# A change to a kernel

A Trainium2 kernel in raw Bass. Each change is traced through the code before it is run; then its result is given, and at the end why.

## The inputs

From the reference program:

~~~python
kernel_name = 'mk_vit_tower_postln_d4_tok_img1024_r4_0de6cd'
~~~

The reference program's inputs, by name, type and shape:

~~~text
x: float32 [32, 3, 96, 96]
L0_tok_W: float32 [256, 768]
L0_tok_b: float32 [256]
L0_tok_cls_token: float32 [1, 1, 256]
L0_tok_pos_embedding: float32 [1, 37, 256]
L0_attn_Wq: float32 [256, 256]
L0_attn_Wk: float32 [256, 256]
L0_attn_Wv: float32 [256, 256]
L0_attn_Wout: float32 [256, 256]
L0_attn_bout: float32 [256]
L0_ffn_Wr: float32 [256, 8]
L0_ffn_Wg: float32 [8, 256, 512]
L0_ffn_Wu: float32 [8, 256, 512]
L0_ffn_Wd: float32 [8, 512, 256]
L1_attn_splat_positions: float32 [64, 256]
L1_attn_splat_log_scales: float32 [64]
L1_attn_splat_amplitudes: float32 [64]
L1_attn_Wv: float32 [256, 256]
L1_attn_Wo: float32 [256, 256]
L1_ffn_w_gate: float32 [16, 256]
L1_ffn_w1_e: float32 [16, 128, 256]
L1_ffn_w3_e: float32 [16, 128, 256]
L1_ffn_w2_e: float32 [16, 256, 128]
L1_ffn_w1_s: float32 [256, 256]
L1_ffn_w3_s: float32 [256, 256]
L1_ffn_w2_s: float32 [256, 256]
L2_attn_Wq: float32 [256, 256]
L2_attn_Wk: float32 [256, 256]
L2_attn_Wv: float32 [256, 256]
L2_attn_Wf1: float32 [256, 32]
L2_attn_Wf2: float32 [32, 512]
L2_attn_Wg1: float32 [256, 32]
L2_attn_Wg2: float32 [32, 256]
L2_attn_Wo: float32 [256, 256]
L2_attn_norm_w: float32 [256]
L2_ffn_w_gate: int32 [768, 256]
L2_ffn_w_up: int32 [768, 256]
L2_ffn_w_down: int32 [256, 768]
L3_attn_Wqkv_w: float32 [768, 256]
L3_attn_Wqkv_b: float32 [768]
L3_attn_conv_w: float32 [256, 256, 3]
L3_attn_conv_b: float32 [256]
L3_attn_out_w: float32 [256, 256]
L3_attn_out_b: float32 [256]
L3_ffn_r1_w: float32 [128, 262]
L3_ffn_r1_b: float32 [128]
L3_ffn_r2_w: float32 [32, 128]
L3_ffn_w_up: float32 [32, 1024, 256]
L3_ffn_w_down: float32 [32, 256, 512]
L3_ffn_a_up: float32 [16, 256, 256]
L3_ffn_a_down: float32 [16, 256, 128]
~~~

## The kernel

This version passes the check below. Parts that the changes do not touch are left out, as marked.

~~~python
from contextlib import ExitStack
import numpy as np
import concourse.bass as bass
from concourse import mybir
F32 = mybir.dt.float32
I32 = mybir.dt.int32
U32 = mybir.dt.uint32
ALU = mybir.AluOpType
ACT = mybir.ActivationFunctionType
AX = mybir.AxisListType.X
P = 128
B = 32
T = 37
SP = 64
D = 256
KD = D // P
NG = 4
GI = B // NG
GN = GI * T
NT = B * T
# ... lines 21 to 31 left out
NJ = sum(b * n for _, b, n, _ in BLOCKS) + T % 2
NR = sum(max(0, min(b, T - c)) for _, b, _, _ in BLOCKS for c in range(b, T, 2 * b)) + T
LN_EPS = 1e-5
CONST = {}
def build_constants():
# ... lines 37 to 54 left out
    both = lambda f: np.stack([valid & f(*x) for x in lefts], 1)
    parts["left"] = both(lambda lv, j, c: (t > j) & (t < c))
    parts["pick_left"] = both(lambda lv, j, c: t == j)
    parts["right"] = np.stack([valid & (t >= c) & (t <= t_) for lv, t_, c in rights], 1)
    parts["pick_right"] = np.stack([valid & (t == t_) for lv, t_, c in rights], 1)
    parts["head_mean"] = (r[:, None] // 32 == r[None, :] // 32) / 32.0
    parts["pair_mask"] = mask
    parts["head_rows"] = r[:, None] // HD == np.arange(8)[None, :]
    parts["pair_rows"] = r[:, None] // SP == np.arange(2 * HD)[None, :] // HD
    parts["not_before"] = -1.0 * (r[:, None] >= r[None, :])
    parts["slot_base"] = np.broadcast_to(SP * np.arange(32), (P, 32))
    parts["tail"] = np.stack([r < B * T % P, -3.0 * (r >= B * T % P)], 1)
    parts["tril4"] = np.broadcast_to((np.arange(4)[None, :] < np.arange(4)[:, None]).reshape(1, 16), (P, 16))
    at = 0
    out = []
    for name, a in parts.items():
        a = np.asarray(a, np.float32)
# ... lines 72 to 74 left out
    return np.ascontiguousarray(np.concatenate(out, 1))
CONSTS = build_constants()
def bcast(ap, at, n):
    dims = list(ap.ap)
    return bass.AP(ap.tensor, ap.offset, dims[:at + 1] + [[0, n]] + dims[at + 1:])
def tower(nc, inp, out, scratch):
    ctx = ExitStack()
    with ctx:
        def sb(name, shape, dt=F32):
            return ctx.enter_context(nc.sbuf_tensor(name, shape, dt))
        def sem(name):
            return ctx.enter_context(nc.semaphore(name))
        hP = sb("hP", [P, KD, B, SP])
        acc = sb("acc", [P, KD, NT])
        xc = sb("xc", [P, KD, NT])
        rs = sb("rs", [P, NT])
        aT = sb("aT", [P, KD, B, CP])
        ring = sb("ring", [P, 2, RING])
        cst = sb("cst", [P, CONSTS.shape[1]])
        wA = sb("wA", [P, WA])
        arena = sb("arena", [P, AR])
        spare = sb("spare", [P, SPARE])
        zcol = sb("zcol", [P, 1])
        epscol = sb("epscol", [P, 1])
        PS = ctx.enter_context(nc.psum_tensor("PS", [P, 8, 512], F32))
# ... lines 100 to 112 left out
        def hpair(k, p):
            return hP[:, k, 2 * p:2 * p + 2, :].rearrange("q a t -> q (a t)")
# ... lines 115 to 120 left out
        pads_zeroed = sem("pads_zeroed")
# ... lines 122 to 141 left out
        def block_before(eng, n):
            eng.wait_ge(h_ready, NG * (n + 1))
        NH = B // 4
        RES_END = {0: NH, 2: NH + NG, 4: NH + 2 * NG, 6: 2 * NH + 2 * NG}
        def ln_pe(layer):
            pe = nc.tensor
            if layer % 2:
                pe.wait_ge(ffn_acc, FFN_END[layer])
            else:
                pe.wait_ge(res_ready, RES_END[layer])
            for g in range(NG):
                for k in range(KD):
                    mm = pe.matmul(PS[:, g, 0:GN], const("mean"), acc[:, k, g * GN:(g + 1) * GN],
                                   start=(k == 0), stop=(k == KD - 1))
                mm.then_inc(mean_ready, 1)
            for g in range(NG):
                pe.wait_ge(sq_ready, NG * layer + g + 1)
                for k in range(KD):
                    mm = pe.matmul(PS[:, NG + g, 0:GN], const("mean"), acc[:, k, g * GN:(g + 1) * GN],
                                   start=(k == 0), stop=(k == KD - 1))
                mm.then_inc(var_ready, 1)
        def ln_dve(layer):
            v = nc.vector
            for g in range(NG):
                n = NG * layer + g + 1
                sl = slice(g * GN, (g + 1) * GN)
                v.wait_ge(mean_ready, n)
                v.tensor_tensor(xc[:, :, sl], acc[:, :, sl], bcast(PS[:, g, 0:GN], 0, KD),
                                ALU.subtract).then_inc(xc_ready, 1)
            for g in range(NG):
                n = NG * layer + g + 1
                sl = slice(g * GN, (g + 1) * GN)
                v.wait_ge(xc_ready, n)
                v.wait_ge(rstd_ready, n)
                for k in range(KD):
                    ins = v.tensor_tensor(hgroup(k, g), compact(xc[:, k, sl]), compact(rs[:, sl]), ALU.mult)
                ins.then_inc(h_ready, 1)
        def ln_act(layer):
            a = nc.scalar
            for g in range(NG):
                n = NG * layer + g + 1
                sl = slice(g * GN, (g + 1) * GN)
                a.wait_ge(xc_ready, n)
                a.activation(acc[:, :, sl], xc[:, :, sl], ACT.Square).then_inc(sq_ready, 1)
            for g in range(NG):
                n = NG * layer + g + 1
                sl = slice(g * GN, (g + 1) * GN)
                a.wait_ge(var_ready, n)
                ins = a.activation(rs[:, sl], PS[:, NG + g, 0:GN], ACT.Ln, bias=epscol[:, 0:1])
            act_then(ins)
            for g in range(NG):
                sl = slice(g * GN, (g + 1) * GN)
                a.activation(rs[:, sl], rs[:, sl], ACT.Exp, scale=-0.5).then_inc(rstd_ready, 1)
        def per(ap, n):
            return bass.AP(ap.tensor, ap.offset, list(ap.ap) + [[0, n]])
        def start_sync():
            nc.sync.dma_start(cst[:, :], inp["consts"]).then_inc(cst_loaded, 16)
        def start_pool():
            pool = nc.gpsimd
            pool.memset(hP[:, :, :, :], 0.0).then_inc(pads_zeroed, 1)
# ... lines 202 to 212 stand in the diff
        tok_side = tw(2 * (T + 2)).rearrange("q (k n) -> q k n", k=2)
        tok_pos = arena[:, 4 * 6 * GT:4 * 6 * GT + 2 * T].rearrange("q (k n) -> q k n", k=2)
        tok_x = arena[:, 0:4 * 6 * GT].rearrange("q (g k n) -> q g k n", g=4, k=6)
        x_loaded = [sem(f"x_loaded{g}") for g in range(NG)]
        tok_ready = sem("tok_ready")
        def tok_sync():
            sp = nc.sync
            sp.dma_start(wA[:, 0:6 * D + 2 * (T + 2)], inp["tok_w"]).then_inc(wA_loaded, 16)
            for g in range(NG):
                sp.dma_start(tok_x[:, g].rearrange("q k n -> q (k n)"), inp["patches"][g]).then_inc(x_loaded[g], 16)
# ... lines 223 to 258 left out
        def project_dve(bias):
            v = nc.vector
            for g in range(NG):
                proj_count["n"] += 1
                v.wait_ge(proj_ready, proj_count["n"])
                for c in range(KD):
                    ins = v.scalar_tensor_tensor(out=compact(acc[:, c, g * GN:(g + 1) * GN]),
# ... lines 266 to 268 left out
        HN = 4 * T
        ma = carve(arena, AR)
        q_s = ma(2 * NT).rearrange("q (c n) -> q c n", c=2)
# ... lines 272 to 311 left out
        CHUNK, CHUNK_BANK, CHUNK_PREV, CHUNK_READ = {}, {}, {}, {}
        for m in range(2):
# ... lines 314 to 323 left out
            for (kind, j), bank in zip(keys, banks):
# ... lines 325 to 327 left out
                CHUNK_BANK[key] = bank
                CHUNK_PREV[key] = last.get(bank)
                last[bank] = key
# ... lines 331 to 334 left out
                else:
                    CHUNK_READ[key] = (heads_read, 1 + sum(s is heads_read for s, _ in CHUNK_READ.values()))
        PROLOGUE_LAST = {4: ("v", 1), 5: ("k", 2), 6: ("q", 2)}
        def await_read(eng, m, kind, j):
            s, n = CHUNK_READ[m, kind, j]
            eng.wait_ge(s, n)
        def await_keys(eng, m, j):
            eng.wait_ge(keys_spread, m * NH + j + 1)
# ... lines 343 to 355 left out
        def attention_pe(m, wq, wk, wv, wo, conv):
# ... lines 357 to 361 left out
            def heads(kind, j, w):
                bank = begin(kind, j)
# ... lines 364 to 368 left out
            def value_rows(j):
                bank = begin("v", j)
# ... lines 371 to 377 left out
            def convolve(j):
                bank = begin("c", j)
# ... lines 380 to 387 left out
            def project(j):
                bank = begin("o", j)
# ... lines 390 to 467 left out
        def attention_act(m, bias):
# ... lines 469 to 472 left out
            def evacuate_turned(n):
# ... lines 474 to 476 left out
                src = PS[:, 4:6, :].rearrange("q b (m i t) -> q (b m) i t", m=4, i=2)
                a.activation(pt_s, src[:, :, :, 0:T], ACT.Copy).then_inc(pt_ready, 1)
            def evacuate_heads(kind, j):
                key = (m, kind, j)
                a.wait_ge(chunk_ready, CHUNK[key] + 1)
                src = PS[:, CHUNK_BANK[key], 0:2 * HN].rearrange("q (c i t) -> q c i t", c=2, i=4)
# ... lines 483 to 489 left out
                if bias is None:
                    a.activation(dst, src, ACT.Identity, bias=zcol[:, 0:1], scale=scale).then_inc(heads_read, 1)
                else:
                    a.activation(dst[:, 0], src[:, 0], ACT.Identity, bias=bias[:, b:b + 1], scale=scale)
                    a.activation(dst[:, 1], src[:, 1], ACT.Identity, bias=bias[:, b + 1:b + 2],
# ... lines 495 to 526 left out
        def attention_dve(m, vbias, obias):
            v = nc.vector
            def shift(n):
                src = PS[:, 2 * (n % 2):2 * (n % 2) + 2, 0:8 * T].rearrange("q b (h j) -> q b h j", h=8)
# ... lines 531 to 535 left out
                if m:
                    dve_then(v.tensor_tensor(dst.rearrange("q (b h) j -> q b h j", b=2), src,
# ... lines 538 to 540 left out
                else:
                    dve_then(v.tensor_reduce(mx.rearrange("q (b h) -> q b h", b=2), src, AX, ALU.max))
                    v.tensor_tensor(dst.rearrange("q (b h) j -> q b h j", b=2), src,
# ... lines 544 to 565 left out
            def residual(j):
                v.wait_ge(chunk_ready, CHUNK[m, "o", j] + 1)
                for c in range(KD):
                    ins = v.scalar_tensor_tensor(out=acc[:, c, j * HN:(j + 1) * HN].rearrange("q (i t) -> q i t", i=4),
# ... lines 570 to 603 left out
        a0_wv = w0(512).rearrange("q (k n) -> q k n", k=2)
        a0_wo = w0(512).rearrange("q (k n) -> q k n", k=2)
        a0_b = w0(2)
        attn0_loaded = sem("attn0_loaded")
        rows_cleared = sem("rows_cleared")
        def block0_loads():
# ... lines 610 to 616 stand in the diff
            block_before(nc.tensor, 0)
            nc.tensor.wait_ge(attn0_loaded, 16)
            attention_pe(0, a0_wq, a0_wk, a0_wv, a0_wo, None)
            ln_pe(0)
        def block0_act():
            block_before(nc.scalar, 0)
            attention_act(0, None)
            ln_act(0)
        def block0_dve():
            block_before(nc.vector, 0)
            nc.vector.wait_ge(attn0_loaded, 16)
            attention_dve(0, None, a0_b)
            ln_dve(0)
# ... lines 630 to 632 left out
        tmp = fa(4 * GN).rearrange("q (s c n) -> q s c n", s=2, c=2)
        cb = fa(2 * NT).rearrange("q (s n) -> q s n", s=2)
        FA = fa.at
        ffn_up = sem("ffn_up")
        ffn_sg = sem("ffn_sg")
        ffn_hid = sem("ffn_hid")
        ffn_down = sem("ffn_down")
        ffn_out = sem("ffn_out")
        ffn_acc = sem("ffn_acc")
        ring_full = [sem(f"ring_full{i}") for i in range(2)]
# ... lines 643 to 648 stand in the diff
            FFN_STEP[n], FFN_OG[n], FFN_RING[n], FFN_CB[n] = count
            count[0] += e * NG * u
            count[1] += e * NG
            count[2] += e // 2 if w else 0
            count[3] += e // 2 if w else 0
            FFN_END[n] = count[1]
# ... lines 655 to 657 left out
        def ffn_loop(eng, n, body):
            body(0, True)
            if FFN[n][0] > 2:
                with eng.Fori(1, FFN[n][0] // 2) as i:
                    body(i, False)
        def ffn_sync(n, wait_combine):
            sp = nc.sync
            E, U, w, r = FFN[n]
# ... lines 666 to 690 stand in the diff
            S = len(order)
            def body(i, first):
                base = FFN_STEP[n] + i * S
                ogs = FFN_OG[n] + i * 2 * NG
                def out_product(x, step, ogs):
                    s, g, u = order[x]
                    pe.wait_ge(ffn_hid, step + 1)
                    if u == 0 and not (isinstance(ogs, int) and ogs + s * NG + g < 2):
                        pe.wait_ge(ffn_out, ogs + s * NG + g - 1)
                    for c in range(KD):
                        at = u * UNIT + 4 * P + c * P
                        mm = pe.matmul(PS[:, 4 + 2 * (g % 2) + c, 0:GN], ring[:, s, at:at + P], hact[:, x % 2, :],
                                       start=(u == 0), stop=(u == U - 1))
                    mm.then_inc(ffn_down, 1)
                for x, (s, g, u) in enumerate(order):
                    step = base + x
                    if g == 0 and u == 0:
                        if weights_ready:
                            weights_ready(pe)
                        else:
                            pe.wait_ge(ring_full[s], 16 * (FFN_RING[n] + i + 1))
                    if not (isinstance(step, int) and step < 2):
                        pe.wait_ge(ffn_hid, step - 1)
                    for b in range(2):
                        for k in range(KD):
                            at = u * UNIT + (2 * b + k) * P
                            mm = pe.matmul(PS[:, 2 * (x % 2) + b, 0:GN], ring[:, s, at:at + P], hgroup(k, g),
                                           start=(k == 0), stop=(k == KD - 1))
                    mm.then_inc(ffn_up, 1)
                    if x:
# ... lines 721 to 726 stand in the diff
            body.last()
        def ffn_act(n):
            a = nc.scalar
            order = ffn_order(n)
            def body(i, first):
                for x in range(len(order)):
                    step = FFN_STEP[n] + i * len(order) + x
                    a.wait_ge(ffn_up, step + 1)
                    if not (isinstance(step, int) and step < 2):
                        a.wait_ge(ffn_hid, step - 1)
                    a.activation(sg[:, x % 2, :], PS[:, 2 * (x % 2), 0:GN], ACT.Silu).then_inc(ffn_sg, 1)
            ffn_loop(a, n, body)
        def ffn_begin_dve():
            v = nc.vector
# ... lines 741 to 747 stand in the diff
            S = len(order)
            v.wait_ge(acc_begun, (n + 1) // 2)
            def body(i, first):
                def hidden(x):
                    step = FFN_STEP[n] + i * S + x
                    v.wait_ge(ffn_sg, step + 1)
                    if not (isinstance(step, int) and step < 2):
                        v.wait_ge(ffn_down, step - 1)
                    v.tensor_tensor(hact[:, x % 2, :], sg[:, x % 2, :], PS[:, 2 * (x % 2) + 1, 0:GN],
                                    ALU.mult).then_inc(ffn_hid, 1)
                def add_output(s, g, i, peeled):
                    og = FFN_OG[n] + i * 2 * NG + s * NG + g
                    sl = slice(g * GN, (g + 1) * GN)
                    v.wait_ge(ffn_down, FFN_STEP[n] + i * S + (s * NG + g + 1) * U)
                    if not (isinstance(og, int) and og < 2):
                        v.wait_ge(ffn_acc, og - 1)
                    src = PS[:, 4 + 2 * (g % 2):6 + 2 * (g % 2), 0:GN]
                    if r is None:
                        if s:
                            v.wait_ge(ffn_acc, og - 3)
                        v.tensor_tensor(tmp[:, g % 2], src, acc[:, :, sl], ALU.add).then_inc(ffn_out, 1)
# ... lines 769 to 790 stand in the diff
            steps["dve"] += 1
# ... lines 792 to 806 stand in the diff
        gate_loaded = sem("gate_loaded")
        gate_ready = sem("gate_ready")
        gate_shifted = sem("gate_shifted")
        gate_exp = sem("gate_exp")
        comb_ready = sem("comb_ready")
        combT_ready = sem("combT_ready")
        combT_copied = sem("combT_copied")
        comb_stored = sem("comb_stored")
        ga = carve(arena, AR)
        ga(FA)
        g_lg, g_gt, g_eq, g_pre, g_sel, g_rst, g_e, g_c = [ga(256) for _ in range(8)]
        g_m8 = ga(128).rearrange("q (a b) -> q a b", b=8)
        g_room, g_sum, g_rec = ga(64), ga(64), ga(64)
# ... lines 820 to 830 stand in the diff
            pe = nc.tensor
            pe.wait_ge(comb_ready, c + 1)
            for p in range(NP):
                mm = pe.transpose(PS[0:E, p // 4, (p % 4) * P:(p % 4 + 1) * P], tile3(g_c, E)[:, p, :], ident)
            mm.then_inc(combT_ready, 1)
        def combine_dve(c, E):
            v = nc.vector
            v.wait_ge(combT_ready, c + 1)
            src = PS[0:E, 0:4, :].rearrange("q b (a t) -> q (b a) t", t=SP)[:, :, 0:T]
            v.tensor_copy(g_T[0:E].rearrange("q (a t) -> q a t", t=T), src).then_inc(combT_copied, 1)
        def combine_sync(c, E):
            nc.sync.wait_ge(combT_copied, c + 1)
            nc.sync.dma_start(scratch[c, 0:E, :], g_T[0:E]).then_inc(comb_stored, 16)
            nc.sync.wait_ge(comb_stored, 16 * (c + 1))
        g0_w = gate_w[:, 0:16].rearrange("q (k e) -> q k e", k=2)
        g1_w = gate_w[:, 16:48].rearrange("q (k e) -> q k e", k=2)
        def block1_sync():
            nc.sync.dma_start(gate_w[:, :], inp["gates"]).then_inc(gate_loaded, 16)
            ffn_sync(1, lambda sp: combine_sync(0, 8))
        def block1_pe():
            block_before(nc.tensor, 1)
            nc.tensor.wait_ge(gate_loaded, 16)
            logits_pe(g0_w, 8)
            combine_pe(0, 8)
            nc.tensor.wait_ge(combT_copied, 1)
            ffn_pe(1)
            ln_pe(1)
        def block1_act():
            a = nc.scalar
            block_before(a, 1)
            a.wait_ge(gate_shifted, 1)
            a.activation(tile3(g_e, 8), tile3(g_e, 8), ACT.Exp).then_inc(gate_exp, 1)
            ffn_act(1)
            ln_act(1)
        def block1_dve():
            v = nc.vector
            block_before(v, 1)
            ffn_begin_dve()
            v.wait_ge(gate_ready, 1)
            lg, gt, eq, pre, sel, rst, e, c = [tile3(x, 8) for x in (g_lg, g_gt, g_eq, g_pre, g_sel, g_rst, g_e, g_c)]
            dve_then(v.tensor_copy(lg, PS[:, 0, 0:128].rearrange("q (a b) -> q a b", b=8)))
            choose_dve(lg, 16, 8, 2, sel, (g_m8, gt, eq, pre, g_room[:, 0:16]), rst)
            v.tensor_tensor(e, lg, per(g_m8[:, :, 0], 8), ALU.subtract).then_inc(gate_shifted, 1)
            v.wait_ge(gate_exp, 1)
            dve_then(v.tensor_tensor(c, e, sel, ALU.mult))
# ... lines 876 to 879 left out
            ffn_dve(1)
            ln_dve(1)
# ... lines 882 to 889 left out
        sp_sq = s2(2 * NT).rearrange("q (k n) -> q k n", k=2)
        sp_raw = s2(NT)
# ... lines 892 to 918 left out
        def block2_pe():
            pe = nc.tensor
            block_before(pe, 2)
# ... lines 922 to 931 left out
            for p in range(NP):
                if p >= 4:
                    pe.wait_ge(sp_v_evac, p - 3)
                for k in range(KD):
                    mm = pe.matmul(PS[:, 4 + p % 4, 0:D], hpair(k, p), sp_wv[:, k, :], start=(k == 0), stop=(k == 1))
# ... lines 937 to 976 left out
        def block2_act():
            a = nc.scalar
            block_before(a, 2)
# ... lines 980 to 985 left out
            for g in range(NG):
                a.wait_ge(sp_d2_ready, g + 1)
                sl = slice(g * GN, (g + 1) * GN)
                a.activation(sp_raw[0:S2, sl], sp_raw[0:S2, sl], ACT.Exp, scale=sp_col[0:S2, 3:4]).then_inc(sp_exp_ready, 1)
# ... lines 990 to 995 left out
        def block2_dve():
            v = nc.vector
            block_before(v, 2)
# ... lines 999 to 1036 left out
                if p >= 2:
                    v.wait_ge(sp_u_ready, p - 1)
                v.tensor_copy(sp_cb[0:S2, p % 2], per(sp_c[0:S2, 2 * p:2 * p + 2], P)).then_inc(sp_c_ready, 1)
                if p >= 2:
                    out_rows_of(p - 2)
            out_rows_of(NP - 2)
# ... lines 1043 to 1076 stand in the diff
            s4 = g_e.rearrange("q (a b) -> q a b", b=4)
            t1, gs = g_gt[:, 0:64], g_room
            dve_then(v.tensor_tensor(gs, s4[:, :, 0], s4[:, :, 1], ALU.add))
# ... lines 1080 to 1108 stand in the diff
        gs_w1 = w4(2 * M).rearrange("q (k n) -> q k n", k=2)
        gs_nw = w4(2)
        gs_wo = w4(2 * D).rearrange("q (k n) -> q k n", k=2)
        gs_w2 = w4(H8 * M)
        gs_RT = w4(2 * 4 * NR).rearrange("q (i c n) -> q i c n", i=2, c=4)
        gs_R = w4(2 * 4 * NR).rearrange("q (c i n) -> q c i n", i=2, c=4)
# ... lines 1115 to 1119 left out
        gs_q, gs_k = [s4_(2 * NT).rearrange("q (p c i t) -> q p c i t", p=NP, c=2, i=2) for _ in range(2)]
        gs_v = s4_(NP * D).rearrange("q (p n) -> q p n", p=NP)
        gs_lf, gs_s = [s4_(8 * 512).rearrange("q (x n) -> q x n", x=8) for _ in range(2)]
        gs_L = s4_(4 * 512).rearrange("q (s i n) -> q s i n", s=2, i=2)
        gs_qv = s4_(512)
        gs_A = carve(acc[:, :, :].rearrange("q k n -> q (k n)"), KD * NT)(16 * NR).rearrange(
            "q (i b c t) -> q i b c t", i=2, b=4, c=2)
        gs_qx = carve(rs, NT)(2 * 2 * 2 * NR).rearrange("q (s x n) -> q s x n", s=2, x=4)
# ... lines 1128 to 1131 left out
        gs_neg, gs_sum, gs_rec = [sx(8) for _ in range(3)]
        gs_ox = ring[:, 0, 3 * UNIT:3 * UNIT + 4 * NR].rearrange("q (x n) -> q x n", x=4)
        gs_out = ring[:, 1, 3 * UNIT:3 * UNIT + 4 * T].rearrange("q (x t) -> q x t", x=4)
        gs_rms = arena[:, 0:2 * NT].rearrange("q (c n) -> q c n", c=2)
        gs_sq = arena[:, 2 * NT:4 * NT].rearrange("q (c n) -> q c n", c=2)
# ... lines 1137 to 1166 left out
        def half(i):
            return slice(i * SP, (i + 1) * SP)
        def pair_f(x):
            return gs_t12[0:DK, 2 * x:2 * x + 2, :].rearrange("q a t -> q (a t)")
        def block4_pe():
            pe = nc.tensor
            block_before(pe, 4)
            pe.wait_ge(wA_loaded, 48 + 32)
            n = 0
            for g in range(NG):
# ... lines 1177 to 1192 left out
                for p in range(4 * g, 4 * g + 4):
                    if p >= 4:
                        pe.wait_ge(gs_v_evac, p - 3)
                    for k in range(KD):
                        mm = pe.matmul(PS[:, 4 + p % 4, 0:D], hpair(k, p), gs_wv[:, k, :], start=(k == 0),
# ... lines 1198 to 1210 left out
            def left_decays(n):
                pe.wait_ge(gs_lf_ready, n // 4 + 1)
                pe.wait_ge(gs_a, 2 * n)
                for i in range(2):
                    pe.matmul(PS[0:NJ, 4 + i, :], const("left")[half(i)], gs_lf[half(i), n % 8, :], start=True,
                              stop=True).then_inc(gs_zl, 1)
            def slot_rows(n):
                pe.wait_ge(gs_s_ready, n // 4 + 1)
                pe.wait_ge(gs_r, 2 * n)
                for i in range(2):
                    pe.matmul(PS[0:NJ, 2 + i, :], const("pick_left")[half(i)], gs_s[half(i), n % 8, :], start=True,
# ... lines 1222 to 1234 left out
            def right_decays(n):
                if n:
                    pe.wait_ge(gs_lt, 2 * n)
                for c in range(4):
                    for i in range(2):
                        mm = pe.matmul(PS[:, 6 + i, c * NR:(c + 1) * NR], gs_lf[half(i), n % 8, c * P:(c + 1) * P],
                                       const("right")[half(i)], start=True, stop=True, skip_group_check=True)
                        if c == 3:
                            mm.then_inc(gs_zr, 1)
            def slots(p):
# ... lines 1245 to 1249 left out
                for i in range(2):
                    for h in range(H8):
                        e = h % 2
                        mm = pe.matmul(PS[half(e), 2 + i, (h // 2) * NR:(h // 2 + 1) * NR],
# ... lines 1254 to 1351 left out
        def block4_act():
# ... lines 1353 to 1355 left out
            def log_forget(x):
# ... lines 1357 to 1359 left out
                bank = (5 + x) % 4 if x < 4 else 1
# ... lines 1361 to 1388 left out
            for g in range(NG):
                for c in range(KD):
                    x = 2 * g + c
                    a.wait_ge(gs_zg, x + 1)
                    a.activation(agroup(c, g), compact(PS[:, 2 + x % 2, 0:GN]), ACT.Sigmoid).then_inc(gs_gated, 1)
# ... lines 1394 to 1447 left out
            for g in range(NG):
                a.wait_ge(gs_aT, 4 * g + 4)
                sl = slice(g * GN, (g + 1) * GN)
# ... lines 1451 to 1453 left out
            for g in range(NG):
                a.wait_ge(gs_means, g + 1)
                sl = slice(g * GN, (g + 1) * GN)
                ins = a.activation(gs_rms[:, :, sl], PS[:, 2 * g:2 * g + 2, 0:GN], ACT.Ln, bias=epscol[:, 0:1])
            act_then(ins)
            for g in range(NG):
                sl = slice(g * GN, (g + 1) * GN)
                a.activation(gs_rms[:, :, sl], gs_rms[:, :, sl], ACT.Exp, scale=-0.5).then_inc(gs_rstd, 1)
# ... lines 1462 to 1554 left out
        def block4_dve():
# ... lines 1556 to 1558 left out
            def log_forget(x):
# ... lines 1560 to 1562 left out
                bank = (5 + x) % 4 if x < 4 else 1
                v.tensor_scalar(gs_s[:, x % 8, :], PS[:, bank, :], 0.0, None, ALU.min).then_inc(gs_min, 1)
# ... lines 1565 to 1592 left out
            def pairs(q):
                if q:
                    v.wait_ge(gs_o2, q)
                for i in range(2):
                    v.wait_ge(gs_b, 2 * q + i + 1)
                    src = PS[0:NJ, 4 * i:4 * i + 2, 0:4 * NR].rearrange("q b (h t) -> q b h t", h=4)
                    v.tensor_tensor(gs_B[0:NJ, i], src, bcast(bcast(const("pair_mask")[0:NJ, :], 0, 4), 0, 2),
                                    ALU.mult).then_inc(gs_bm, 1)
            def masked(n):
                v.wait_ge(gs_at, 4 * n + 4)
                v.wait_ge(gs_slots, 2 * n)
                for i in range(2):
                    src = PS[0:NJ, 4:8, 2 * i * NR:2 * (i + 1) * NR].rearrange("q b (c t) -> q b c t", c=2)
# ... lines 1606 to 1639 left out
            for g in range(NG):
                v.wait_ge(gs_rstd, g + 1)
                sl = slice(g * GN, (g + 1) * GN)
# ... lines 1643 to 1651 left out
        def block5_sync():
            nc.sync.wait_ge(ffn_down, FFN_STEP[5])
# ... lines 1654 to 1660 left out
        def block5_pe():
            block_before(nc.tensor, 5)
            ffn_pe(5, lambda pe: pe.wait_ge(dequantized, 2))
# ... lines 1664 to 1709 left out
        NTL = len(TILES)
# ... lines 1711 to 1786 left out
        def block7_sync():
            sp = nc.sync
            sp.wait_ge(h_ready, NG * 6)
            sp.dma_start(wA[:, r7_at:r7_end], inp["router"]).then_inc(gate_loaded, 16)
            for dst, row in ((r1m, 0), (r1z, 5)):
                sp.dma_start(dst, inp["router_stats"][row:row + 1, :].broadcast_to([P, P])).then_inc(gate_loaded, 16)
            sp.dma_start(r1s[0:5, :], inp["router_stats"][0:5, :]).then_inc(gate_loaded, 16)
            def expert_up(x, e):
                src = inp["experts"][bass.ds(e, 1)].rearrange("a q n -> q (a n)")
                sp.dma_start(ex_w[x][:, 0:UPW], src[:, 0:UPW]).then_inc(ex_full[x], 16)
            def expert_down(x, e):
                src = inp["experts"][bass.ds(e, 1)].rearrange("a q n -> q (a n)")
                sp.dma_start(ex_w[x][:, UPW:RING], src[:, UPW:RING]).then_inc(ex_down_full[x], 16)
            def adapter(y, K):
                src = inp["ffn3"][bass.ds(K, 1)].rearrange("a q n -> q (a n)")
                sp.dma_start(ad_w[:, y, :], src).then_inc(ad_full[y], 16)
            sp.wait_ge(ffn_down, FFN_STEPS)
# ... lines 1804 to 1808 left out
            sp.wait_ge(res_ready, RES_END[6])
# ... lines 1810 to 1812 left out
            sp.wait_ge(rows_scattered, 16 * 2 * NTL)
            src = inp["rows"].rearrange("(j q) d -> q j d", q=P)
            for x in range(4):
                sp.dma_start(xg[:, 4 * x:4 * x + 4], src[:, 4 * x:4 * x + 4]).then_inc(xg_loaded[x], 16)
            def pair_up(y, K):
                sp.wait_ge(ex_up, K - 1)
                for b in range(2):
                    expert_up(2 * y + b, 2 * K + b)
            def pair_down(y, K):
                sp.wait_ge(ex_down, 2 * K - 2)
# ... lines 1823 to 1826 left out
            def store_rows(y, J):
                sp.wait_ge(ex_out, J + 1)
                sp.dma_start(inp["yrows"][bass.ds(J * P, P), :], ye[:, y, :]).then_inc(ye_stored[y], 16)
# ... lines 1830 to 1841 left out
            for h, tiles in enumerate(HALVES):
                sp.wait_ge(router_dve, ROUTER["out%d" % h])
                full = [i for i, n in tiles if n == P]
                rws = out_rows[full[0] * P:(full[-1] + 1) * P, :].rearrange("(i q) d -> q i d", q=P)
                sp.dma_start(rws, X[:, full[0]:full[-1] + 1]).then_inc(all_stored, 16)
                for i, n in tiles:
                    if n < P:
                        sp.dma_start(out_rows[i * P:i * P + n, :], X[0:n, i, :]).then_inc(all_stored, 16)
            sp.wait_ge(all_stored, 16 * 3)
        def flat(banks, n):
            return [(b, min(512, n - 512 * j)) for j, b in enumerate(banks)]
        def block7_pe():
# ... lines 1854 to 1865 left out
            for g in range(NG):
                sl = slice(g * GN, (g + 1) * GN)
# ... lines 1868 to 1876 left out
            for g in range(NG):
                sl = slice(g * GN, (g + 1) * GN)
                pe.matmul(PS[:, 4 + g, 0:GN], r1s[0:5, :], statT[0:5, sl], start=False, stop=True).then_inc(r_h1p, 1)
# ... lines 1880 to 1953 left out
            def body(i, first):
                for y in range(2):
                    J = 2 * i + y
# ... lines 1957 to 1969 left out
        def block7_act():
# ... lines 1971 to 1992 left out
            def body(i, first):
                for y in range(2):
                    J = 2 * i + y
# ... lines 1996 to 2012 left out
        def block7_pool():
# ... lines 2014 to 2022 left out
            def body(i, first):
                for y in range(2):
                    J = 2 * i + y
                    if not first:
                        po.wait_ge(ad_up, J - 1)
                    src = xe[:, bass.ds(po.snap(J * D) if not first else J * D, D)]
                    po.tensor_copy(ex_x[:, y].rearrange("q k n -> q (k n)"), src).then_inc(ex_x_ready, 1)
# ... lines 2030 to 2041 left out
        def block7_dve():
# ... lines 2043 to 2086 left out
            pr, score, weight, sel, gt, eq, pre, rst, t8, kept, slot, rank = small
# ... lines 2088 to 2105 left out
            S = lambda x: x[0:E7]
# ... lines 2107 to 2123 left out
            before = [PS[:, 5 + j, 0:NTL * E7].rearrange("q (e i) -> q e i", i=NTL) for j in range(2)]
            dve_then(v.tensor_scalar(room7, PS[:, 7, 0:E7], -1.0, float(CAP), ALU.mult, ALU.add))
            v.tensor_tensor(turned(pre), before[1], per(room7, NTL), ALU.is_lt)
            dve_then(v.tensor_tensor(turned(slot), before[1], per(room7, NTL), ALU.min))
            v.tensor_tensor(eq, eq, pre, ALU.mult)
            dve_then(v.tensor_tensor(turned(slot), turned(slot), before[0], ALU.add))
            v.tensor_tensor(slot, slot, bcast(const("slot_base"), 0, NTL), ALU.add)
            dve_then(v.tensor_tensor(turned(kept), turned(eq), marks[:, 0], ALU.add))
            flat2 = lambda x: x.rearrange("q i e -> q (i e)")
            dve_then(v.tensor_tensor_scan(flat2(rank), flat2(rst), flat2(kept), 0.0, ALU.mult, ALU.add))
            v.tensor_reduce(c7[:, 0, :], kept, AX, ALU.add)
            dve_then(v.tensor_tensor(rank, rank, kept, ALU.mult))
            for k in range(2):
                v.scalar_tensor_tensor(out=gt, in0=rank, scalar=k + 1.0, in1=slot, op0=ALU.is_equal, op1=ALU.mult)
                dve_then(v.scalar_tensor_tensor(out=t8, in0=rank, scalar=k + 1.0, in1=weight, op0=ALU.is_equal,
                                                op1=ALU.mult))
                v.tensor_reduce(c7[:, 1 + k, :], gt, AX, ALU.add)
# ... lines 2141 to 2147 left out
            def evacuate(y, J):
                v.wait_ge(ex_down, 2 * J + 2)
                if not isinstance(J, int):
# ... lines 2151 to 2154 left out
            def body(i, first):
                for y in range(2):
                    J = 2 * i + y
                    v.wait_ge(ex_sg_ready, J + 1)
                    if not first:
# ... lines 2160 to 2162 left out
                    if not first:
# ... lines 2164 to 2167 left out
                    if y or not first:
# ... lines 2169 to 2197 left out
        def _(sp):
# ... lines 2199 to 2209 left out
        def _(pool):
# ... lines 2211 to 2217 left out
        def _(pe):
# ... lines 2219 to 2229 left out
        def _(act):
# ... lines 2231 to 2240 left out
        def _(dve):
# ... lines 2242 to 2251 left out
def rows(w):
    k = w.shape[0] // P
    return w.reshape(k, P, w.shape[1]).transpose(1, 0, 2).reshape(P, -1)
def columns(b):
    return b.reshape(-1, P).T
def units(wg, wu, wd):
    e, _, f = wg.shape
    u = f // P
    g = wg.reshape(e, KD, P, u, P).transpose(0, 2, 3, 1, 4).reshape(e, P, u, KD * P)
    p = wu.reshape(e, KD, P, u, P).transpose(0, 2, 3, 1, 4).reshape(e, P, u, KD * P)
    d = wd.reshape(e, u, P, D).transpose(0, 2, 1, 3)
    return np.concatenate([g, p, d], 3).reshape(e, P, u * UNIT)
def lay_out(i):
    t = lambda w: np.swapaxes(w, -1, -2)
    a = {"consts": CONSTS}
    x = i["x"].reshape(NG, GI, 3, 6, 16, 6, 16).transpose(0, 2, 4, 6, 1, 3, 5).reshape(NG, 6, P, -1)
    a["patches"] = x.transpose(0, 2, 1, 3).reshape(NG, P, -1)
    side = np.concatenate([i["L0_tok_pos_embedding"][0], i["L0_tok_b"][None], i["L0_tok_cls_token"][0]])
    a["tok_w"] = np.concatenate([rows(t(i["L0_tok_W"])), rows(t(side))], 1)
    a["attn0"] = np.concatenate([rows(t(i["L0_attn_Wq"])), rows(t(i["L0_attn_Wk"])), rows(t(i["L0_attn_Wv"])), rows(t(i["L0_attn_Wout"])), columns(i["L0_attn_bout"])], 1)
    a["gates"] = np.concatenate([rows(i["L0_ffn_Wr"]), rows(t(i["L1_ffn_w_gate"]))], 1)
    a["ffn0"] = units(i["L0_ffn_Wg"], i["L0_ffn_Wu"], i["L0_ffn_Wd"])
    a["splat"] = np.concatenate([rows(t(i["L1_attn_splat_positions"])), rows(i["L1_attn_Wv"]), rows(i["L1_attn_Wo"])], 1)
# ... lines 2275 to 2283 stand in the diff
    a["slots_2"] = np.concatenate([i["L2_attn_Wf2"], np.pad(i["L2_attn_Wg2"], ((0, 0), (0, D)))], 0)
    a["ffn2"] = units(t(i["L2_ffn_w_gate"])[None], t(i["L2_ffn_w_up"])[None], t(i["L2_ffn_w_down"])[None])[0]
    w, b = i["L3_attn_Wqkv_w"], i["L3_attn_Wqkv_b"]
    conv = i["L3_attn_conv_w"]
    a["attn3"] = np.concatenate(
# ... lines 2289 to 2292 left out
    up = t(i["L3_ffn_w_up"]).reshape(32, KD, P, 1024).transpose(0, 2, 1, 3).reshape(32, P, -1)
    down = t(i["L3_ffn_w_down"]).reshape(32, 4, P, D).transpose(0, 2, 1, 3).reshape(32, P, -1)
    a["experts"] = np.concatenate([up, down], 2)
    r1 = t(i["L3_ffn_r1_w"])
    a["router"] = np.concatenate([rows(r1[0:D]), t(i["L3_ffn_r2_w"]), i["L3_ffn_r1_b"][:, None]], 1)
    a["router_stats"] = r1[D:]
    gate, upper = np.split(t(i["L3_ffn_a_up"]), 2, axis=-1)
    a["ffn3"] = units(gate, upper, t(i["L3_ffn_a_down"]))
    return {k: np.ascontiguousarray(v) for k, v in a.items()}
def kernel(**inputs):
    import concourse.bacc as bacc
    from concourse.bass_utils import run_bass_kernel_spmd
    arrays = {f"in_{k}": v for k, v in lay_out({k: np.asarray(v) for k, v in inputs.items()}).items()}
    nc = bacc.Bacc("TRN2", target_bir_lowering=False, num_devices=1)
    inp = {k[3:]: nc.dram_tensor(k, v.shape, mybir.dt.from_np(v.dtype), kind="ExternalInput").ap()
           for k, v in arrays.items()}
    out = nc.dram_tensor("out", (B, T, D), F32, kind="ExternalOutput").ap()
    scratch = nc.dram_tensor("scratch", (3, 32, NT), F32, kind="Internal").ap()
    for name in ("rows", "yrows"):
        inp[name] = nc.dram_tensor(name, (16 * P, D), F32, kind="Internal").ap()
    tower(nc, inp, out, scratch)
    r = run_bass_kernel_spmd(nc, [arrays], core_ids=[0])
    return r.results[0]["out"]
~~~

## The check

Each version is built for the chip and then run in the instruction-level simulator with its race detector on. The run must end, and the outputs must be finite and agree with the reference within bounds. A version can fail by a data race, a semaphore race, a deadlock, NaN or inf, wrong values, a read of memory that it has not written, or a refusal by the build. The simulator fills memory that was never written with NaN and refuses most reads of bytes that still belong to an earlier tile.

## Change 1, to the kernel above

~~~diff
--- before.py
+++ after.py
@@ -202,11 +202,10 @@
             pool.memset(aT[:, :, :, :], 0.0).then_inc(pads_zeroed, 1)
             pool.memset(zcol[:, :], 0.0).then_inc(pads_zeroed, 1)
             pool.memset(epscol[:, :], LN_EPS).then_inc(pads_zeroed, 1)
-            pool.memset(one_rows[:, :], 1.0).then_inc(pads_zeroed, 1)
             attention_pads_pool()
         def start_engine(eng):
             eng.wait_ge(cst_loaded, 16)
-            eng.wait_ge(pads_zeroed, 5)
+            eng.wait_ge(pads_zeroed, 4)
         GT = GI * (T - 1)
         tw = carve(wA, WA)
         tok_w = tw(6 * D).rearrange("q (k n) -> q k n", k=6)
@@ -610,7 +609,7 @@
             clear = aT[:, :, :, :].rearrange("q k a t -> q (k a t)")[:, 0:8 * D]
             cleared = inp["rows"].rearrange("(x q y) d -> x q (y d)", x=2, q=P)
             nc.sync.dma_start(wA[:, tw.at:w0.at], inp["attn0"]).then_inc(attn0_loaded, 16)
-            nc.sync.wait_ge(pads_zeroed, 5)
+            nc.sync.wait_ge(pads_zeroed, 4)
             for x in range(2):
                 nc.sync.dma_start(cleared[x], clear).then_inc(rows_cleared, 16)
         def block0_pe():
@@ -643,6 +642,7 @@
         cb_full = [sem(f"cb_full{i}") for i in range(2)]
         acc_begun = sem("acc_begun")
         FFN = {1: (8, 4, "ffn0", 0), 3: (18, 1, "ffn1", 1), 5: (2, 3, None, None)}
+        SHARED = {3: 2}
         FFN_STEP, FFN_OG, FFN_RING, FFN_CB, FFN_END = {}, {}, {}, {}, {}
         count = [0, 0, 0, 0]
         for n, (e, u, w, r) in FFN.items():
@@ -666,25 +666,30 @@
             S = 2 * NG * U
             def weights(i, s):
                 if n > 1 or not isinstance(i, int):
-                    before = FFN_STEP[n] if isinstance(i, int) else FFN_STEP[n] + i * S - S + (s + 1) * NG * U
+                    before = FFN_STEP[n] if isinstance(i, int) and i == 0 else FFN_STEP[n] + i * S - S + (s + 1) * NG * U
                     sp.wait_ge(ffn_down, before)
                 src = inp[w][bass.ds(2 * i + s, 1)].rearrange("a q n -> q (a n)")
                 sp.dma_start(ring[:, s, 0:U * UNIT], src).then_inc(ring_full[s], 16)
             def combine(i, s):
                 if not isinstance(i, int):
                     sp.wait_ge(ffn_out, FFN_OG[n] + i * 2 * NG - 2 * NG + (s + 1) * NG)
-                row = scratch[r, bass.ds(2 * i + s, 1), :]
+                row = scratch[r, bass.ds(2 * i + s - SHARED.get(n, 0), 1), :]
                 sp.dma_start(cb[:, s, :], row.broadcast_to([P, NT])).then_inc(cb_full[s], 16)
             for s in range(2):
                 weights(0, s)
+            begun = 1
+            if n in SHARED:
+                begun = 2
+                for s in range(2):
+                    weights(1, s)
             wait_combine(sp)
             for s in range(2):
-                combine(0, s)
-            with sp.Fori(1, E // 2) as i:
+                combine(begun - 1, s)
+            with sp.Fori(begun, E // 2) as i:
                 for s in range(2):
                     weights(i, s)
                     combine(i, s)
-        def ffn_pe(n, weights_ready=None):
+        def ffn_pe(n, weights_ready=None, first_steps_done=None):
             pe = nc.tensor
             U = FFN[n][1]
             order = ffn_order(n)
@@ -721,6 +726,9 @@
                         out_product(x - 1, step - 1, ogs)
                     elif not first:
                         out_product(S - 1, step - 1, ogs - 2 * NG)
+                if first and first_steps_done:
+                    pe.wait_ge(ffn_hid, base + S)
+                    first_steps_done()
                 body.last = lambda: out_product(S - 1, FFN_STEP[n] + FFN[n][0] // 2 * S - 1,
                                                 FFN_END[n] - 2 * NG)
             ffn_loop(pe, n, body)
@@ -741,7 +749,7 @@
             for k in range(KD):
                 ins = v.tensor_copy(acc[:, k, :].rearrange("q (a t) -> q a t", t=T), hP[:, k, :, 0:T])
             ins.then_inc(acc_begun, 1)
-        def ffn_dve(n):
+        def ffn_dve(n, beside=iter(())):
             v = nc.vector
             E, U, w, r = FFN[n]
             order = ffn_order(n)
@@ -769,22 +777,38 @@
                         v.wait_ge(ffn_out, og + 1)
                         v.tensor_copy(acc[:, :, sl], tmp[:, g % 2]).then_inc(ffn_acc, 1)
                         return
+                    if n in SHARED and peeled:
+                        if s and g == 0:
+                            v.wait_ge(cb_full[s], 16 * (FFN_CB[n] + 1))
+                        v.tensor_tensor(acc[:, :, sl], acc[:, :, sl], src, ALU.add).then_inc(ffn_out, 1)
+                        v.wait_ge(ffn_out, og + 1)
+                        v.memset(tmp[:, g % 2, 0, 0:1], 0.0).then_inc(ffn_acc, 1)
+                        return
                     if g == 0:
                         v.wait_ge(cb_full[s], 16 * (FFN_CB[n] + i + 1))
                     v.tensor_tensor(tmp[:, g % 2], src, bcast(cb[:, s, sl], 0, KD), ALU.mult).then_inc(ffn_out, 1)
                     v.wait_ge(ffn_out, og + 1)
                     v.tensor_tensor(acc[:, :, sl], acc[:, :, sl], tmp[:, g % 2], ALU.add).then_inc(ffn_acc, 1)
                 for x, (s, g, u) in enumerate(order):
+                    if first and x < 6:
+                        next(beside, None)
                     hidden(x)
+                    if first and x < 6:
+                        next(beside, None)
                     if u == 0:
                         if x:
                             add_output(*order[x - 1][:2], i, first)
                         elif not first:
                             add_output(1, NG - 1, i - 1, False)
+                for _ in beside:
+                    pass
                 body.last = lambda: add_output(1, NG - 1, E // 2 - 1, False)
             ffn_loop(v, n, body)
             body.last()
-        def choose_dve(vals, R, E, k, sel, work, reset, before=None):
+        def choose_dve(*operands):
+            for _ in choose_steps_dve(*operands):
+                pass
+        def choose_steps_dve(vals, R, E, k, sel, work, reset):
             v = nc.vector
             m8, gt, eq, pre, room = work
             v.memset(reset, 1.0).then_inc(dve_step, 1)
@@ -792,15 +816,19 @@
             for i in range(R):
                 ins = v.max(m8[:, i, :], vals[:, i, :])
             dve_then(ins)
+            yield
             dve_then(v.memset(reset[:, :, 0:1], 0.0))
             thr = per(m8[:, :, k - 1], E)
             v.tensor_tensor(eq, vals, thr, ALU.is_equal)
             dve_then(v.tensor_tensor(gt, vals, thr, ALU.is_gt))
+            yield
             v.tensor_tensor_scan(pre.rearrange("q a b -> q (a b)"), reset.rearrange("q a b -> q (a b)"),
                                  eq.rearrange("q a b -> q (a b)"), 0.0, ALU.mult, ALU.add)
             dve_then(v.tensor_reduce(room, gt, AX, ALU.add))
+            yield
             dve_then(v.tensor_scalar(room, room, -1.0, float(k), ALU.mult, ALU.add))
             dve_then(v.tensor_tensor(pre, pre, per(room, E), ALU.is_le))
+            yield
             dve_then(v.tensor_tensor(eq, eq, pre, ALU.mult))
             dve_then(v.tensor_tensor(sel, gt, eq, ALU.add))
         gate_w = sb("gate_w", [P, 48])
@@ -820,11 +848,11 @@
         g_T = ga(NT)
         def tile3(ap, E):
             return ap[:, 0:16 * E].rearrange("q (a b) -> q a b", b=E)
-        def logits_pe(w, E):
+        def logits_pe(w, E, bank=0):
             pe = nc.tensor
             for p in range(NP):
                 for k in range(KD):
-                    mm = pe.matmul(PS[:, 0, p * E:(p + 1) * E], hpair(k, p), w[:, k, :], start=(k == 0),
+                    mm = pe.matmul(PS[:, bank, p * E:(p + 1) * E], hpair(k, p), w[:, k, :], start=(k == 0),
                                    stop=(k == KD - 1))
             mm.then_inc(gate_ready, 1)
         def combine_pe(c, E):
@@ -1043,34 +1071,37 @@
             out_rows_of(NP - 1)
             project_dve([zcol[:, 0:1]] * 2)
             ln_dve(2)
-        one_rows = sb("one_rows", [2, NT])
-        one_stored = sem("one_stored")
         def block3_pool():
-            nc.gpsimd.wait_ge(pads_zeroed, 5)
-            nc.gpsimd.dma_start(scratch[1, 16:18, :], one_rows[:, :]).then_inc(one_stored, 16)
+            block_before(nc.gpsimd, 3)
+            for s in range(2):
+                nc.gpsimd.memset(cb[:, s, :], 1.0).then_inc(cb_full[s], 16)
         def block3_sync():
-            def combined(sp):
-                combine_sync(1, 16)
-                sp.wait_ge(one_stored, 16)
-            ffn_sync(3, combined)
+            ffn_sync(3, lambda sp: combine_sync(1, 16))
         def block3_pe():
-            block_before(nc.tensor, 3)
-            logits_pe(g1_w, 16)
-            combine_pe(1, 16)
-            nc.tensor.wait_ge(combT_copied, 2)
-            ffn_pe(3)
+            pe = nc.tensor
+            block_before(pe, 3)
+            logits_pe(g1_w, 16, 7)
+            pe.wait_ge(gate_exp, 2)
+            def turn_combine():
+                combine_pe(1, 16)
+                pe.wait_ge(combT_copied, 2)
+            ffn_pe(3, first_steps_done=turn_combine)
             ln_pe(3)
         def block3_act():
             a = nc.scalar
             block_before(a, 3)
             a.wait_ge(gate_ready, 2)
-            a.activation(g_e, PS[:, 0, 0:256], ACT.Sigmoid).then_inc(gate_exp, 1)
+            a.activation(g_e, PS[:, 7, 0:256], ACT.Sigmoid).then_inc(gate_exp, 1)
             ffn_act(3)
             ln_act(3)
         def block3_dve():
             v = nc.vector
             block_before(v, 3)
             ffn_begin_dve()
+            ffn_dve(3, gate3_dve())
+            ln_dve(3)
+        def gate3_dve():
+            v = nc.vector
             v.wait_ge(gate_exp, 2)
             E = 16
             sc, gt, eq, pre, sel, rst, c, mk = [tile3(x, E) for x in (g_e, g_gt, g_eq, g_pre, g_sel, g_rst, g_c, g_lg)]
@@ -1080,29 +1111,36 @@
             for x, y in ((0, 2), (0, 3), (1, 2), (1, 3), (2, 3)):
                 dve_then(v.tensor_tensor(t1, s4[:, :, x], s4[:, :, y], ALU.add))
                 dve_then(v.tensor_tensor(gs, gs, t1, ALU.max))
+                if x == 1:
+                    yield
+            yield
             g3 = gs.rearrange("q (p g) -> q p g", g=4)
             other = bass.AP(g3.tensor, g3.offset, [g3.ap[0], g3.ap[1], [0, 4], g3.ap[2]])
             own = per(g3, 4)
             cmp4 = lambda x: x[:, 0:256].rearrange("q (p g o) -> q p g o", g=4, o=4)
             v.tensor_tensor(cmp4(g_eq), other, own, ALU.is_equal)
             dve_then(v.tensor_tensor(cmp4(g_pre), other, own, ALU.is_gt))
+            yield
             dve_then(v.tensor_tensor(tile3(g_eq, 16), tile3(g_eq, 16), bcast(const("tril4"), 0, 16), ALU.mult))
             dve_then(v.tensor_tensor(g_pre, g_pre, g_eq, ALU.add))
+            yield
             dve_then(v.tensor_reduce(g_sum, g_pre.rearrange("q (a b) -> q a b", b=4), AX, ALU.add))
             dve_then(v.tensor_scalar(g_sum, g_sum, 2.0, None, ALU.is_lt))
             dve_then(v.tensor_scalar(g_rec, g_sum, 2.0, -2.0, ALU.mult, ALU.add))
             m4 = g_lg.rearrange("q (a b) -> q a b", b=4)
+            yield
             dve_then(v.tensor_tensor(m4, s4, per(g_sum, 4), ALU.mult))
             dve_then(v.tensor_tensor(m4, m4, per(g_rec, 4), ALU.add))
-            choose_dve(mk, 16, E, 4, sel, (g_m8, gt, eq, pre, g_room[:, 0:16]), rst)
+            yield
+            yield from choose_steps_dve(mk, 16, E, 4, sel, (g_m8, gt, eq, pre, g_room[:, 0:16]), rst)
             dve_then(v.tensor_tensor(c, sc, sel, ALU.mult))
             dve_then(v.tensor_reduce(g_sum[:, 0:16], c, AX, ALU.add))
+            yield
             dve_then(v.tensor_scalar(g_sum[:, 0:16], g_sum[:, 0:16], 1e-6, None, ALU.add))
             dve_then(v.reciprocal(g_rec[:, 0:16], g_sum[:, 0:16]))
             v.tensor_tensor(c, c, per(g_rec[:, 0:16], E), ALU.mult).then_inc(comb_ready, 1)
+            yield
             combine_dve(1, 16)
-            ffn_dve(3)
-            ln_dve(3)
         H8, M, DK = 8, 64, 32
         w4 = carve(wA, WA)
         gs_wq, gs_wk, gs_wv = [w4(2 * D).rearrange("q (k n) -> q k n", k=2) for _ in range(3)]
@@ -2275,9 +2313,9 @@
     a["splat_side"] = np.concatenate([i["L1_attn_splat_positions"], i["L1_attn_splat_log_scales"][:, None],
                                       i["L1_attn_splat_amplitudes"][:, None]], 1)
     half = lambda w: t(w).reshape(D, 2, P).transpose(1, 0, 2)
-    a["ffn1"] = units(np.concatenate([t(i["L1_ffn_w1_e"]), half(i["L1_ffn_w1_s"])]),
-                      np.concatenate([t(i["L1_ffn_w3_e"]), half(i["L1_ffn_w3_s"])]),
-                      np.concatenate([t(i["L1_ffn_w2_e"]), t(i["L1_ffn_w2_s"]).reshape(2, P, D)]))
+    a["ffn1"] = units(np.concatenate([half(i["L1_ffn_w1_s"]), t(i["L1_ffn_w1_e"])]),
+                      np.concatenate([half(i["L1_ffn_w3_s"]), t(i["L1_ffn_w3_e"])]),
+                      np.concatenate([t(i["L1_ffn_w2_s"]).reshape(2, P, D), t(i["L1_ffn_w2_e"])]))
     a["slots"] = np.concatenate([rows(i["L2_attn_Wq"]), rows(i["L2_attn_Wk"]), rows(i["L2_attn_Wv"]),
                                  rows(np.concatenate([i["L2_attn_Wf1"], i["L2_attn_Wg1"]], 1)),
                                  columns(i["L2_attn_norm_w"]), rows(i["L2_attn_Wo"])], 1)
~~~

### Trace

1. The diff, hunk by hunk.
- Start: the memset of `one_rows` goes, and the `pads_zeroed` waits drop from 5 to 4 (both places).
- `SHARED = {3: 2}` is new.
- `ffn_sync`: `weights` takes an int `i` of 1; `combine` shifts its row by 2; block 3 issues `weights(1, s)` and `combine(1, s)` ahead of a `Fori` from 2.
- `ffn_pe`: a `first_steps_done` hook after the peeled trip.
- `ffn_dve`: a generator `beside`, and a peeled branch of `add_output` without `cb`.
- `choose_dve` becomes a generator with a wrapper; its parameter `before` goes.
- `logits_pe` takes a bank; block 3 uses bank 7.
- `block3_pool` memsets `cb[:, s]` to 1.0 and adds 16 to `cb_full[s]`.
- The gate becomes `gate3_dve`, with yields.
- `lay_out` places the two shared halves first in `ffn1`.

2. `pads_zeroed`. The printed memsets are `hP`, `aT`, `zcol`, `epscol`, and formerly `one_rows`: 5, now 4. `attention_pads_pool` is not printed, but 4 follows from the old 5 less one. No printed reader of `one_rows` or `one_stored` remains. Consistent.

3. Rows and weights. `ffn1` is now halves 0, 1 and then experts 0..15. Trip `i`, side `s` loads weight row `2*i+s`; the combine row is `2*i+s-2`. At i=1 that gives rows 0, 1; at i=8 rows 14, 15. Rows 16 and 17 of scratch are no longer needed. The values match.

4. `cb_full` counts. Block 1 has 8 experts, so each side ends at 16·4 = 64 and `FFN_CB[3]` = 4. The Pool memset brings 80, `combine(1, s)` 96, and the loop i=2..8 seven more, 208 in all. DVE in trip i waits for 16·(4+i+1): 96 at i=1 and 208 at i=8. The counts agree. The memset itself waits for `block_before(nc.gpsimd, 3)`, `h_ready` 16, after `ln_dve(2)`, so block 1's waits of at most 64 cannot be confused with it.

5. Could the combine DMA run before the Pool memset? The peeled `add_output` for (s=1, g=0) waits `cb_full[1]` at 80; it runs at x=5. The generator's yields are: two inside the loop (x equals 1 twice), one after it, one after `is_gt`, one after the `g_pre` add, one after `m4 =`, one after the `m4` add, four in `choose_steps_dve`, one after the reduce, one after `comb_ready`: 13. Twelve `next` calls come in x=0..5, so `combine_dve` runs in `for _ in beside`, after the wait. SP waits for `combT_copied`, hence behind that DVE wait. Side 0's memset precedes side 1's, and each Q7 core is FIFO. The memset is ordered before the DMA.

6. Deadlock in the new PE order? PE finishes trip 0 with out products 0..6 issued, waits `ffn_hid` at base+8, then `comb_ready` 2. DVE's hidden(7) needs `ffn_down` of step 6, which is out product 5, issued at x=6. Its last trip-0 `add_output` is order[6], needing out product 6, issued at x=7. DVE then raises `comb_ready`, PE transposes, DVE copies, PE goes on. None of it needs SP. `weights(1, 0)` waits for `FFN_STEP+4`, reached in trip 0, so trip 1's first up matmul gets its ring side. `weights(1, 1)` waits for +8, which is `out_product(S - 1, ...)` in trip 1 at x=0, behind only side 0's weights. No cycle appears.

7. PSUM. Logits go to bank 7; ACT reads it and raises `gate_exp`, and PE waits `pe.wait_ge(gate_exp, 2)` before out products reach bank 7 (g odd, c=1). The transposes write banks 0 to 3 after `ffn_hid` has reached base+8, and each hidden product follows its ACT read by `ffn_sg`; so all eight steps' readers are done. The next up matmul follows `combT_copied` 2. Both reuses are closed.

8. The last output of trip 0. Its `add_output` is deferred: in the loop, at i=1 and x=0, DVE calls `add_output(1, NG - 1, i - 1, False)`. `peeled` is False, so the new branch is not taken. With g=3 there is no `cb_full` wait, and the code runs `v.tensor_tensor(tmp[:, g % 2], src, bcast(cb[:, s, sl], 0, KD), ALU.mult)` with s=1. This reads columns 444..591 of `cb[:, 1]` and needs the Pool's ones there.

Who writes those columns next? `combine(begun - 1, s)` is `combine(1, 1)`, a DMA of expert row 1 over the whole of `cb[:, 1]`. Its guard is `if not isinstance(i, int): sp.wait_ge(ffn_out, ...)`; i is the int 1, so the wait is skipped. In the old loop the same trip waited for `FFN_OG + 8 - 8 + 8`, all eight outputs of trip 0, this read included.

9. Does another wait order that write behind the read? SP's last waits before it are these:
- `ffn_down` at `FFN_STEP+8`: raised by PE's out product 7. DVE's own `add_output` waits for the same value, so it only enables the read and does not follow it.
- `combT_copied` 2: raised by DVE before it enters the loop, so before the read.
- `comb_stored`: the scratch store's own completion.

None is raised after the DVE read. The read raises `ffn_out` to `FFN_OG+8`, and SP first waits for a later value in `combine(2, 0)`, after the DMA. The DMA and DVE accesses of `cb[:, 1]` are therefore unordered. The Trainium skill states that engines run independently and synchronize only through semaphores; the store's latency makes the read likely to win in time, but orders nothing.

10. Remaining places. Side 0 of `cb` has no such reader in trip 0, since all its outputs take the peeled branch. From i=2 on `combine` has its `ffn_out` wait. Peeled adds to `acc` follow `acc_begun`, and each raises `ffn_out` and `ffn_acc` once, so those counts hold. The ring's side 1 is rewritten only after `FFN_STEP+8`, its last out product. Block 7's use of the choosing code lies in lines left out; nothing is concluded there.

11. Weighing. Steps 2 to 7 close. Step 9 leaves an unordered pair on every run: SP's DMA write of `cb[:, 1]` and DVE's read for the last shared output. The values would probably come out right, as the store and a further DMA precede the overwrite; a race detector that follows semaphores should still report the pair. The forecast is a data race in SBUF.

Verdict before the run: it fails with a data race (chance of passing: 8 in 100).

### Result

The version failed with a data race.

~~~text
RaceCondition: Single-core race (core 0)
WRITE(arena) without proper synchronization with prior op READ(arena) which is DVE instruction #586, but this WRITE is only synchronized with DVE instructions through #584. The current op is SDMA packets on HWDGE queue of SP (qSPDynamicHW) engines 0,1,2,3,4,5,6,7,8,9,10,11,12,13,14,15 (#35 on engine 0).
Prior Instruction I-11140 : DVE TensorTensor wait:S[ffn_acc]>=R[DVE_tmp_11137] out=[dt.float32@arena_set+1776:[[19600, 128], [1, 592]]] in=[dt.float32@PS_set+3072:[[4096, 128], [512, 2], [1, 296]], dt.float32@arena_set+4440:[[19600, 128], [0, 2], [1, 296]]] op=AluOpType.mult  update:S[ffn_out]++1
Current Instruction I-128 :  SP DMACopy out=[dt.float32@arena_set+3552:[[19600, 128], [1, 1184]]] in=[dt.float32@scratch_set+39072:[[0, 128], [1, 1184]]] queue=qSPDynamicHW mode=Copy oob_is_err=True cce_op=AluOpType.bypass single_packet=False ant_dge_precooked=True  update:S[cb_full1]+=16
~~~

## Trying a fix

Steps 8 and 9 found this: I-128 is `combine(1, 1)` writing `cb[:, 1]` at 3552, and DVE #586 is the deferred read at 4440. That offset means columns 888 to 1183, since GN is 296. The `ffn_out` guard must also cover integer trip 1.

~~~diff
--- before.py
+++ after.py
@@ -672,5 +672,5 @@
                 sp.dma_start(ring[:, s, 0:U * UNIT], src).then_inc(ring_full[s], 16)
             def combine(i, s):
-                if not isinstance(i, int):
+                if not isinstance(i, int) or i > 0:
                     sp.wait_ge(ffn_out, FFN_OG[n] + i * 2 * NG - 2 * NG + (s + 1) * NG)
                 row = scratch[r, bass.ds(2 * i + s - SHARED.get(n, 0), 1), :]
~~~

At i=1 the guard waits for `FFN_OG[3]` + 4 and + 8; the second value is raised by the read itself. No cycle appears: DVE reaches that read with ring side 0 and out product 7, both independent of the combine DMAs, and its next `cb_full` wait comes later. Trip 0 of block 1 stays unguarded as before. The remaining risk is another race hidden behind the first, in the loop or in lines left out. Chance of passing: 88 in 100.

The patched version passed the check.

The pass confirms that the missing wait was the only fault that the check found; the patched version was not run on a chip. The patch cures the fault. It gives up only the overlap of the `combine(1, 1)` DMA with the deferred output. Side 0's new wait, for +4, holds nothing back: `ffn_out` is already at +7 when DVE raises `combT_copied` to 2. No printed place needs the same mend.

## Why change 1 failed

A buffer that a compute engine reads may be overwritten by a DMA only if that DMA is ordered after the last read: behind a semaphore that the reader raises, or behind something else that is itself ordered after the read. A wait that merely enables that read, or one raised before it, does not order the write behind it. Before the change trip 1 ran inside `Fori` with a symbolic `i`, so the `ffn_out` guard applied.

On a chip nothing orders the two either: the Trainium skill says engines synchronize only through semaphores. The scratch store before the overwrite likely lets the read win, so actual damage is unclear (not run).

The trace in hindsight. The forecast was right, and steps 8 and 9 decided it.

One number is false. Step 8 says "columns 444..591 of `cb[:, 1]`"; `GN` is 8·37 = 296, so group 3 covers columns 888..1183. The conclusion does not depend on it.

Recounted and holding: 13 yields against 12 `next` calls, `cb_full` at 64, 80, 96 and 208, and the `ffn_down` waits at +4 and +8.

Step 2 inferred the pad count with `attention_pads_pool` unprinted, and steps 5 to 8 took the group order from the unprinted `ffn_order`. The patched version's pass settles, for the checker, the doubts about the pad count, PE order and bank 7.

To carry over. When a loop trip is peeled out of a dynamic loop and called with a Python int, check each `isinstance(i, int)` guard for a wait that the int now skips, and look for work of the earlier trip that is deferred into the next one and still reads the buffer.
